# A change to a kernel

A Trainium2 kernel in raw Bass. Each change is traced through the code before it is run; then its result is given, and at the end why.

## The inputs

From the reference program:

~~~python
kernel_name = 'mk_gnn_preln_d4_gnn_r8_c592e9'
~~~

The reference program's inputs, by name, type and shape:

~~~text
x: float32 [2500, 256]
src: int32 [80000]
dst: int32 [80000]
edge_attr_256: float32 [80000, 256]
edge_type_8: int32 [80000]
L0_gnn_W_l: float32 [256, 256]
L0_gnn_W_r: float32 [256, 256]
L0_gnn_b_r: float32 [256]
L1_gnn_W1: float32 [256, 512]
L1_gnn_b1: float32 [512]
L1_gnn_bn_gamma: float32 [512]
L1_gnn_bn_beta: float32 [512]
L1_gnn_W2: float32 [512, 256]
L1_gnn_b2: float32 [256]
L1_gnn_ln_w: float32 [256]
L1_gnn_ln_b: float32 [256]
L1_gnn_gn_w: float32 [256]
L1_gnn_gn_b: float32 [256]
L1_gnn_gn_ms: float32 [256]
L2_gnn_weight: float32 [8, 256, 256]
L2_gnn_bias: float32 [256]
L3_gnn_W: float32 [256, 256]
L3_gnn_a_src: float32 [8, 32]
L3_gnn_a_dst: float32 [8, 32]
L3_gnn_gamma: float32 [256]
L3_gnn_beta: float32 [256]
~~~

## The kernel

This version passes the check below. Parts that the changes do not touch are left out, as marked.

~~~python
from contextlib import ExitStack
import concourse.bass as bass
from concourse import mybir
F32 = mybir.dt.float32
I32 = mybir.dt.int32
F16 = mybir.dt.float16
ALU = mybir.AluOpType
ACT = mybir.ActivationFunctionType
AX = mybir.AxisListType
def gnn_kernel(nc, a, out):
    N, D = a["x"].shape
    E = a["src"].shape[0]
    NW, WN = 20, 125
    GT, TE = 5, 128
    GE = GT * TE
    NG = E // GE
    RING = 5
    CHUNK = 5
    NCH = NG // CHUNK
    WF = WN + 2
    assert NW * WN == N and NG * GE == E and NG % RING == 0 and NG <= 128
    R = a["L2_gnn_weight"].shape[0]
    H, HD = a["L3_gnn_a_src"].shape
    DH = D + H
    CH = CHUNK * H
# ... lines 26 to 29 left out
    BIG = 1e30
# ... lines 31 to 33 left out
    with ExitStack() as ctx:
        def sb(name, shape, dt=F32):
            return ctx.enter_context(nc.sbuf_tensor(name, shape, dt))
        def sem(name):
# ... lines 38 to 47 stand in the diff
        h = sb("h", [WN, NW, D])
        acc = sb("acc", [WN, NW, DH])
        stats = sb("stats", [WN, NW, 6])
# ... lines 51 to 53 left out
        stage = sb("stage", [128, 2 * CHUNK * GT * DH])
        rows_att = stage[:].rearrange("p (r j c) -> p r j c", r=2 * CHUNK, j=GT)
        rows = stage[:, 0:RING * GT * DH].rearrange("p (r j c) -> p r j c", r=RING, j=GT)
        attr = stage[:, RING * GT * DH:RING * GT * (DH + D)].rearrange("p (r j c) -> p r j c", r=RING, j=GT)
        src_idx = sb("src_idx", [128, NG + 2 * CHUNK, GT], I32)
# ... lines 59 to 65 stand in the diff
        ones = sb("ones", [128, 128])
        hT = sb("hT", [128, KD, N])
        scratch = hT[:].rearrange("p k n -> p (k n)")
        onehot_t = scratch[0:WN, 0:GE]
        penalty = scratch[0:WN, GE:2 * GE]
# ... lines 71 to 75 left out
        pieces = stage[0:NG, 0:2 * DH].rearrange("p (t c) -> p t c", t=2)
        piece_sel = stage[0:NG, CHUNK * GT * DH:CHUNK * GT * DH + 2 * N].rearrange("p (t n) -> p t n", t=2)
        dst_k = sb("dst_k", [128, NG, GT])
# ... lines 79 to 82 left out
        s_dst_wide = sb("s_dst_wide", [WN, 2, 2 * CH - H])
        s_src_c = sb("s_src_c", [128, GT, CHUNK, H])
        neg_node = sb("neg_node", [WN, NW])
        piece_max = sb("piece_max", [CH, NCH, 2])
        edges_row = sb("edges_row", [H, NG, 3])
# ... lines 88 to 94 stand in the diff
        z1T = stage[:, 0:KH * N].rearrange("p (k n) -> p k n", k=KH)
        nodes_b = sb("nodes_b", [WN, 2, 2 * D])
        nodesT_b = sb("nodesT_b", [128, 2, 4 * WN])
        onehot = [sb("onehot", [128, GT, WF])[:],
# ... lines 99 to 107 left out
        split = w12[0:WF, 0:CHUNK * DH].rearrange("p (b c) -> p b c", b=CHUNK)
# ... lines 109 to 125 left out
        psum = ctx.enter_context(nc.psum_tensor("psum", [128, 8 * 512], F32))
        bank = [psum[:, 512 * i:512 * i + 512] for i in range(8)]
# ... lines 128 to 134 stand in the diff
        starts_g = stage[0:NG, 7 * GE:8 * GE + 1]
        span_f = sb("span_f", [NG, 6])
        bounds = sb("bounds", [128, NW + RING + 1])
        cmp = sb("cmp", [NG, 2, NW - 1])
        rank = sb("rank", [NG, 7])
        src_g, rel_g, pos_g, win_g, above, inside, order = (scratch[0:NG, GE * k:GE * k + GE] for k in range(7))
# ... lines 141 to 145 left out
        before = sb("before", [128, 128])
# ... lines 147 to 154 left out
        level, run, top = (moves_flat[0:CH, GE * k:GE * k + GE] for k in range(3))
# ... lines 156 to 159 left out
        s_flt, s_lists_t, s_lists = sem("lists_float"), sem("lists_transposed"), sem("lists_ready")
# ... lines 161 to 170 left out
        s_rows = [[sem(f"rows_gathered{l}_{b}") for b in range(RING)] for l in range(3)]
# ... lines 172 to 176 left out
        MM_BASE, EV_BASE = [0, NW, NW, NW + R // 2 * NW], [0, NW, 2 * NW, 2 * NW + R // 2 * NW]
        s_nb, s_nt, s_ntc, s_mm, s_ev = (sem(n) for n in
# ... lines 179 to 182 left out
        s_seen = sem("exponents_seen")
# ... lines 184 to 186 left out
        s_drow, s_pen3 = [sem(f"dst_row_loaded{b}") for b in range(CHUNK)], sem("penalties_loaded")
        s_sel, s_sdst, s_pre, s_lrelu, s_argc, s_expc, s_wt, s_wc, s_msgc = (
            sem(n) for n in ("node_sel_ready", "s_dst_spread", "scores_summed", "scores_leaky", "chunk_exponents", "chunk_exp",
                             "weights_turned", "weights_in_rows", "rows_weighted"))
        s_first, s_more, s_split, s_part = sem("group_summed_first"), sem("window_summed_more"), sem("pieces_split"), [sem(f"piece_written{b}") for b in range(CHUNK)]
        s_max_t, s_max_r, s_piece, s_arg2, s_exp2, s_w2, s_scaled, s_join, s_joined = (
# ... lines 193 to 199 left out
        s_pen, s_pent = sem("starts_ready"), sem("start_table_written")
# ... lines 201 to 206 left out
        def pairs(eng, step):
            for b in range(2):
                step(0, b, True)
            with eng.Fori(1, NW // 2) as i:
                for b in range(2):
                    step(i, b, False)
        def rings(eng, step):
# ... lines 214 to 225 stand in the diff
            first_visit(first)
            with eng.If(eng.snap(end - first) > 1):
                second = nc.s_assert_within(eng.snap(first + 1), 1, NW - 1, skip_runtime_bounds_check_because=why)
                with eng.Fori(second, end) as w:
                    further_visit(w)
        def each_window(eng, g, first_visit, further_visit, by=0):
            visits_of(eng, window_word(eng, g, by), first_visit, further_visit)
        def chunks(eng, step):
            with eng.Fori(0, NCH // 2) as i:
                for p in range(2):
                    step(2 * i + p, i, p, False)
            step(NCH - 1, NCH // 2, 0, True)
        def by_order(eng, when_unsorted, when_sorted):
            eng.wait_ge(s_order, 1)
# ... lines 240 to 246 left out
        class Visits:
            def __init__(self, eng, steps=1):
                self.most = steps * NG * NW + 1
                self.eng, self.reg = eng, eng.alloc_register(f"visits_{nc.next_id()}")
                eng.reg_mov(self.reg, 0)
            def next(self):
                self.eng.reg_add(self.reg, self.reg, 1)
                return self.now()
            def now(self):
                return self.eng.snap(self.reg, min_val=1, max_val=self.most)
# ... lines 257 to 260 left out
        def _(sp):
            for i, n in enumerate(("dst", "src", "edge_type_8")):
                sp.dma_start(raw[:, i, :], a[n].rearrange("(g e) -> g e", e=GE)).then_inc(s_edges, 16)
            sp.dma_start(x[:], a["x"].rearrange("(w p) d -> p w d", p=WN)).then_inc(s_x, 16)
# ... lines 265 to 275 left out
            loads += [(v2[:, i, :], a["L1_gnn_" + n].rearrange("(k p) -> p k", p=128))
                      for i, n in enumerate(("b2", "ln_w", "ln_b", "gn_w", "gn_b", "gn_ms"))]
            assert len(loads) == WEIGHT_LOADS
            with nc.allow_non_contiguous_dma("vectors of a few hundred elements"):
# ... lines 280 to 286 stand in the diff
            with nc.allow_non_contiguous_dma("three numbers a group"):
                sp.dma_start(edge_table, edges_of[:, 0:3]).then_inc(s_edge_t, 16)
            sp.wait_ge(s_edge_t, 16)
            sp.dma_start(edges_row[:].rearrange("p g t -> p (g t)"),
                         edge_table.rearrange("(a g) t -> a (g t)", a=1).broadcast_to([H, 3 * NG])).then_inc(s_edge_row, 16)
            sp.wait_ge(s_h[0], NW)
            sp.dma_start(h_table[0].rearrange("(w p) d -> p w d", p=WN), h[:]).then_inc(s_table[0], 16)
            sp.wait_ge(s_h[1], NW)
            sp.dma_start(h_table[1].rearrange("(w p) d -> p w d", p=WN), h[:]).then_inc(s_table[1], 16)
            attr_h = a["edge_attr_256"].rearrange("(g j p) d -> g p j d", j=GT, p=TE)
            for b in range(RING):
                sp.dma_start(attr[:, b, :, :], attr_h[b, :, :, :]).then_inc(s_attr[b], 16)
            with sp.Fori(0, NG // RING - 1) as i:
                for b in range(RING):
                    sp.wait_ge(s_add, RING * i + b + 1)
# ... lines 302 to 304 left out
            sp.wait_ge(s_z2p, KD * NC)
# ... lines 306 to 309 left out
            def store_xt(i, b, first):
                sp.wait_ge(s_ev, EV_BASE[2] + R // 2 * (2 * i + b + 1))
# ... lines 312 to 315 left out
            def store_hh(i, b, first):
                sp.wait_ge(s_ev, EV_BASE[3] + 2 * i + b + 1)
# ... lines 318 to 320 left out
            sp.wait_ge(s_x_new[3], 1)
            sp.dma_start(out.rearrange("(w p) d -> p w d", p=WN), x[:]).then_inc(s_out, 16)
            sp.wait_ge(s_out, 16)
        @block.gpsimd
        def _(pool):
            nc.gpsimd.memset(ident[:], 0.0)
# ... lines 327 to 332 stand in the diff
            nc.gpsimd.memset(base[:], 0.0)
            nc.gpsimd.iota(tile_iota, [[1, NG * GT]], base=0, channel_multiplier=0, allow_small_or_imprecise_dtypes=True)
            nc.gpsimd.iota(lane_iota, [[1, TE]], base=0, channel_multiplier=0, allow_small_or_imprecise_dtypes=True)
# ... lines 336 to 342 stand in the diff
            nc.gpsimd.affine_select(out=before[:], in_=before[:], compare_op=ALU.is_gt, fill=0.0, base=0,
                                    pattern=[[1, 128]], channel_multiplier=-1)
            nc.gpsimd.affine_select(out=ident[:], in_=ident[:], compare_op=ALU.not_equal, fill=1.0, base=0,
# ... lines 346 to 352 stand in the diff
                for s, n in written:
                    pool.wait_ge(s, n)
                def step(i, b):
                    pool.wait_ge(s_slot[l], RING * i + b + 1)
                    pool.sem_inc(s_begun, 1)
                    for j in range(GT):
                        pool.indirect_dma_start(rows[:, b, j, 0:width], None, table,
                                                bass.IndirectOffsetOnAxis(ap=slot[:, b, j:j + 1], axis=0)
                                                ).then_inc(s_rows[l][b], 16)
# ... lines 362 to 376 left out
            def gather_att(c, i, p, tail):
                for b in range(CHUNK):
                    pool.wait_ge(s_slot[3], CHUNK * c + b + 1)
                    pool.sem_inc(s_begun, 1)
# ... lines 381 to 386 left out
        def _(act):
# ... lines 388 to 394 left out
            def turned(l, blocks):
                def step(i, b, first):
                    act.wait_ge(s_nt, NT_BASE[l] + 2 * i + b + 1)
                    if not first:
                        act.wait_ge(s_mm, MM_BASE[l] + MM_STEPS[l] * (2 * i + b - 1))
                    nc.scalar.activation(nodesT_b[:, b, 0:blocks * WN], bank[b][:, 0:blocks * WN], ACT.Copy
                                         ).then_inc(s_ntc, 1)
# ... lines 402 to 448 left out
            def attention_unsorted():
                visits = Visits(act)
                def visit(w):
                    v = visits.next()
                    act.wait_ge(s_oht, v)
                    nc.scalar.activation(onehot_t[:, 0:4 * TE], bank[0][0:WN, :], ACT.Copy)
                    nc.scalar.activation(onehot_t[:, 4 * TE:], bank[1][0:WN, 0:TE], ACT.Copy).then_inc(s_ohtc, 1)
                    act.wait_ge(s_dec, v)
                    nc.scalar.activation(decay[:], decay[:], ACT.Exp).then_inc(s_dexp, 1)
                    act.wait_ge(s_arg, v)
                    nc.scalar.activation(weight[:], score[:], ACT.Exp).then_inc(s_exp, 1)
                with act.Fori(0, NG) as g:
                    each_window(act, g, visit, visit)
            def attention_sorted():
                visits = Visits(act)
                def load_dst(g, b):
                    act.dma_start(dst_rows[:, b, :], dst_table[bass.ds(g, 1), :].broadcast_to([WN, GE])).then_inc(s_drow[b], 16)
                def load_penalties(c):
                    for b in range(CHUNK):
                        act.dma_start(pen_att[H * b:H * b + H, :],
                                      start_table[bass.ds(CHUNK * c + b, 1), :].broadcast_to([H, GE + 1])).then_inc(s_pen3, 16)
                def select(b, word, loads):
                    act.wait_ge(s_drow[b], 16 * loads)
                    def visit(ahead):
                        def body(w):
                            v = visits.next()
                            act.wait_ge(s_sdst, act.snap(v + 1) if ahead else v)
                            nc.scalar.activation(s_dst_wide[:, b % 2, CH - H:CH], window(s_dst, w), ACT.Copy)
                            nc.scalar.activation(node_sel[:, b % 2, :], dst_rows[:, b, :], ACT.Abs, bias=neg_node[:, bass.ds(w, 1)])
                            act.drain()
                            nc.scalar.activation(node_sel[:, b % 2, :], node_sel[:, b % 2, :], ACT.Relu,
# ... lines 480 to 524 stand in the diff
                        act.dma_start(level2.rearrange("p (c b t) -> p c b t", b=CHUNK, t=2)[:, :, b, :],
                                      max_table[H * b:H * b + H, :].rearrange("p (c t) -> p c t", t=2)).then_inc(s_max_r, 16)
                act.wait_ge(s_arg2, 1)
# ... lines 528 to 534 left out
        def _(pe):
# ... lines 536 to 543 left out
            nc.tensor.transpose(bank[4][0:1, 0:NG], span_f[:, 2:3], ident[0:NG, 0:NG]).then_inc(s_lists_t, 1)
# ... lines 545 to 547 left out
            def turn(l, blocks):
                def step(i, b, first):
                    pe.wait_ge(s_nb, NB_BASE[l] + 2 * i + b + 1)
                    if not first:
                        pe.wait_ge(s_ntc, NTC_BASE[l] + 2 * i + b - 1)
                    for k in range(blocks):
                        last = nc.tensor.transpose(bank[b][:, WN * k:WN * k + WN], nodes_b[:, b, 128 * k:128 * k + 128],
                                                   ident[0:WN, 0:WN])
                    last.then_inc(s_nt, 1)
# ... lines 557 to 567 left out
            def sums(l, width, ready, after=lambda i, b: None):
                visits = Visits(pe)
                nc.tensor.matmul(bank[6][0:WN, 0:width], ident[:, 0:WN], zeros[:, 0:width], start=True, stop=True).then_inc(s_sum[l], 1)
                def step(i, b):
                    def visit(w):
                        pe.wait_ge(s_onehot[l], visits.next())
                        for j in range(GT):
                            last = nc.tensor.matmul(bank[6 + b % 2][0:WN, 0:width], onehot[b % 2][:, j, 0:WN], rows[:, b, j, 0:width],
                                                    start=(j == 0), stop=(j == GT - 1))
                        last.then_inc(s_sum[l], 1)
                    ready(i, b)
                    each_window(pe, RING * i + b, visit, visit, by=int(l == 2))
                    after(i, b)
# ... lines 581 to 592 left out
            def products0(i, b, first):
                pe.wait_ge(s_ntc, NTC_BASE[0] + 2 * i + b + 1)
                if not first:
                    pe.wait_ge(s_ev, EV_BASE[0] + 2 * i + b - 1)
# ... lines 597 to 609 left out
            pe.wait_ge(s_ev, EV_BASE[0] + NW)
            permute(lambda k: ident[:], lambda o, n: zeros[:, 0:n], True, False).then_inc(s_turned, 1)
# ... lines 612 to 617 left out
            permute(lambda k: ident[:], lambda o, n: zeros[:, 0:n], False, True).then_inc(s_turned, 1)
# ... lines 619 to 647 left out
            def out_back(i, b, first):
                pe.wait_ge(s_ob, 2 * i + b + 1)
                if not first:
                    pe.wait_ge(s_ev, EV_BASE[1] + 2 * i + b - 1)
# ... lines 652 to 656 left out
            def products2(i, b, first):
                pe.wait_ge(s_ntc, NTC_BASE[2] + 2 * i + b + 1)
                for q in range(R // 2):
                    if not (first and b == 0):
                        pe.wait_ge(s_ev, EV_BASE[2] + R // 2 * (2 * i + b - 1) + q + 1)
# ... lines 662 to 669 left out
            nc.tensor.transpose(bank[6][0:1, 0:NG], span_f[:, 2:3], ident[0:NG, 0:NG]).then_inc(s_lists_t, 1)
            pe.wait_ge(s_lists, 2)
            sums(2, D, lambda i, b: pe.wait_ge(s_rows[2][b], 16 * GT * (i + 1)))
            def products3(i, b, first):
                pe.wait_ge(s_ntc, NTC_BASE[3] + 2 * i + b + 1)
                if not first:
                    pe.wait_ge(s_ev, EV_BASE[3] + 2 * i + b - 1)
# ... lines 677 to 681 left out
            def attention_unsorted():
                visits, tiles = Visits(pe), Visits(pe, GT)
                def group(b, p):
                    def visit(w):
# ... lines 686 to 690 left out
                        for j in range(GT):
                            pe.wait_ge(s_diag, tiles.next())
# ... lines 693 to 710 left out
            def attention_sorted():
                visits, spreads = Visits(pe), Visits(pe)
                def spread_s_dst(b, word):
                    def visit(first):
                        def body(w):
                            pe.wait_ge(s_sel, spreads.next())
                            for lo, hi in ((0, 512), (512, GE)):
                                last = nc.tensor.matmul(pre[:, lo:hi],
                                                        s_dst_wide[:, b % 2, CH - H - H * b:2 * CH - H - H * b],
                                                        node_sel[:, b % 2, lo:hi], start=first, stop=False)
# ... lines 721 to 759 stand in the diff
                    last = nc.tensor.transpose(second[:, t, :], run2.rearrange("p (g t) -> p g t", t=2)[:, :, t], ident[0:H, 0:H])
                last.then_inc(s_w2, 1)
# ... lines 762 to 771 left out
        def _(dve):
# ... lines 773 to 777 left out
            V.memset(flt[:, 3, GE - 1:GE], 1.0).then_inc(s_flt, 1)
# ... lines 779 to 787 left out
            V.tensor_scalar(starts_g[:, 1:GE], flt[:, 3, 0:GE - 1], -BIG, None, ALU.mult).then_inc(s_pen, 1)
# ... lines 789 to 791 left out
            def span(windows):
# ... lines 793 to 797 left out
                V.tensor_scalar(rank[:, 2:3], rank[:, 1:2], 1.0, 32.0, ALU.add, ALU.mult)
                dve.drain()
                V.tensor_tensor(span_f[:, 2:3], rank[:, 2:3], rank[:, 0:1], ALU.add)
                dve.drain()
# ... lines 802 to 815 stand in the diff
                node = order
            V.tensor_copy(span_f[:, 2:3], span_f[:, 2:3]).then_inc(s_flt, 1)
            dve.wait_ge(s_lists_t, 1)
            for i, t in enumerate((dst_f, src_idx, dst_k)):
                for j in range(GT):
# ... lines 821 to 827 stand in the diff
            V.tensor_reduce(unsorted[:, 0:1], seq[0:1, 2, :], AX.X, ALU.max)
            dve.drain()
# ... lines 830 to 852 left out
            def fill_slot(idx, g, b, l):
                V.tensor_copy(slot[:, b, :], idx[:, bass.ds(g, 1), :].rearrange("p g j -> p (g j)")).then_inc(s_slot[l], 1)
            def onehots(g, w, l, q, nodes=dst_f):
                V.scalar_tensor_tensor(onehot[q][:, :, 0:WN],
# ... lines 857 to 859 left out
                                       ALU.subtract, ALU.is_equal).then_inc(s_onehot[l], 1)
            def onehots_att(g, w, q, nodes, width):
                V.scalar_tensor_tensor(onehot[q][:, :, 0:width],
                                       nodes[:, bass.ds(g, 1), :].rearrange("p g (j n) -> p (g j) n", n=1).broadcast_to([128, GT, width]),
                                       bounds[:, bass.ds(w, 1)],
                                       lane_att[:, 0:width].rearrange("p (j n) -> p j n", j=1).broadcast_to([128, GT, width]),
                                       ALU.subtract, ALU.is_equal).then_inc(s_onehot[3], 1)
            def window_register():
                reg = dve.alloc_register(f"window_{nc.next_id()}")
# ... lines 869 to 872 left out
            def hold(reg, w):
                dve.reg_add(reg, dve.snap(w), 0)
            def sums(l, width, idx, before, after=lambda i, b: None):
                for b in range(RING - 1):
                    fill_slot(idx, b, b, l)
                visits, pending = Visits(dve), window_register()
# ... lines 879 to 881 left out
                def add_pending(b):
                    w = held(pending)
                    dve.drain()
                    dve.wait_ge(s_sum[l], visits.now())
                    V.tensor_tensor(acc[:, bass.ds(w, 1), 0:width].rearrange("p w d -> p (w d)"),
                                    acc[:, bass.ds(w, 1), 0:width].rearrange("p w d -> p (w d)"),
                                    bank[6 + b % 2][0:WN, 0:width], ALU.add)
                def step(i, b):
                    g = RING * i + b
                    last = ring_before(b)
                    before(i, b)
                    def first_visit(w):
                        visits.next()
                        if last % 2 != b % 2:
                            onehots(g, w, l, b % 2, nodes)
                            add_pending(last)
                        else:
                            add_pending(last)
                            onehots(g, w, l, b % 2, nodes)
                        hold(pending, w)
                        fill_slot(idx, g + RING - 1, last, l)
                    def further_visit(w):
                        visits.next()
                        add_pending(b)
                        onehots(g, w, l, b % 2, nodes)
                        hold(pending, w)
                    each_window(dve, g, first_visit, further_visit, by=int(l == 2))
                    after(i, b)
# ... lines 910 to 926 left out
            V.tensor_tensor(share[:], reach[:, 0:NW], reach[:, 1:NW + 1], ALU.subtract).then_inc(s_share, 1)
# ... lines 928 to 972 left out
            V.tensor_copy(inside, pos_g).then_inc(s_digits, 1)
# ... lines 974 to 990 left out
            def take0(i, b, first):
                w = 2 * i + b
                dve.wait_ge(s_mm, MM_BASE[0] + w + 1)
                V.tensor_tensor(prod[:, b, :], bank[2 + b][0:WN, 0:D], bias0[:], ALU.add).then_inc(s_ev, 1)
# ... lines 995 to 1055 left out
            V.tensor_tensor(sc1[:, 1, :], v1[:, 2, :], sc1[:, 1, :], ALU.subtract).then_inc(s_bn, 1)
# ... lines 1057 to 1108 left out
            V.tensor_tensor(t2[:, 7, :], t2[:, 7, :], t2[:, 1, :], ALU.subtract).then_inc(s_fin, 1)
            def take1(i, b, first):
                w = 2 * i + b
                dve.wait_ge(s_obt, w + 1)
                V.tensor_tensor(prod[:, b, :], bank[2 + b][0:WN, 0:D], window(h, w), ALU.add).then_inc(s_ev, 1)
# ... lines 1114 to 1119 left out
            def stage_h(l):
                def step(i, b, first):
                    dve.wait_ge(s_h[l], 2 * i + b + 1)
                    if not first:
                        dve.wait_ge(s_nt, NT_BASE[l] + 2 * i + b - 1)
                    V.tensor_copy(nodes_b[:, b, 0:D], window(h, 2 * i + b)).then_inc(s_nb, 1)
                return step
            def take2(i, b, first):
                if not first:
                    dve.wait_ge(s_xt[b], 16 * i)
                for q in range(R // 2):
                    dve.wait_ge(s_mm, MM_BASE[2] + R // 2 * (2 * i + b) + q + 1)
                    V.tensor_copy(xt_out[:, b, 2 * D * q:2 * D * q + 2 * D], bank[2 + q][0:WN, :]).then_inc(s_ev, 1)
# ... lines 1133 to 1149 left out
            dve.drain()
            span(offset[0:NG, 1:NW])
# ... lines 1152 to 1158 stand in the diff
            V.tensor_tensor(acc[:, :, 0:D], acc[:, :, 0:D], bias_rel[:].rearrange("p (a d) -> p a d", a=1).broadcast_to([WN, NW, D]),
                            ALU.add)
# ... lines 1161 to 1166 left out
            def take3(i, b, first):
# ... lines 1168 to 1177 left out
                V.tensor_reduce(hh_out[:, b, D:DH], prod[:, 0, :].rearrange("p (h d) -> p h d", h=H), AX.X, ALU.add
                                ).then_inc(s_ev, 1)
# ... lines 1180 to 1187 left out
            def attention_unsorted():
                visits, tiles = Visits(dve), Visits(dve, GT)
                V.memset(run_max[:], -BIG)
                dve.drain()
                def group(c, p, i):
                    def run_group(b):
                        g = CHUNK * c + b
                        rows_b = rows_att[:, bass.ds(b + CHUNK * p, 1), :, :].rearrange("p r j c -> p (r j) c")
                        def visit(w):
                            v = visits.next()
                            mine = acc[:, bass.ds(w, 1), :].rearrange("p w d -> p (w d)")
# ... lines 1199 to 1202 left out
                            for j in range(GT):
# ... lines 1204 to 1207 left out
                                dve.wait_ge(s_spread, tiles.next())
# ... lines 1209 to 1225 left out
                            V.tensor_tensor(decay[:], window(run_max, w), node_ref[:, H:2 * H], ALU.subtract).then_inc(s_dec, 1)
# ... lines 1227 to 1252 left out
                        V.tensor_copy(slot[:, bass.ds(b + CHUNK * p, 1), :].rearrange("p g j -> p (g j)"),
                                      src_idx[:, bass.ds(g + 2 * CHUNK, 1), :].rearrange("p g j -> p (g j)")).then_inc(s_slot[3], 1)
                    return run_group
                def step(c, i, p, tail):
                    with dve.Fori(0, CHUNK) as b:
                        group(c, p, i)(b)
                chunks(dve, step)
# ... lines 1260 to 1274 stand in the diff
                    n = level_.shape[1]
                    V.tensor_tensor_scan(run_, penalties[:, 0:n], level_, -BIG, ALU.add, ALU.max)
# ... lines 1277 to 1284 stand in the diff
                    V.tensor_tensor(level, pre, level, ALU.max).then_inc(s_lrelu, 1)
                    dve.drain()
                    dve.wait_ge(s_pen3, 16 * CHUNK * (c + 1))
                    maxima(pen_att, level, run, top)
# ... lines 1289 to 1317 stand in the diff
                V.tensor_tensor(node_of(all_nodes), bounds[0:NG, 0:NW].rearrange("p (w n) -> p w n", n=1).broadcast_to([NG, NW, WN]),
                                lanes[0:NG, 0:WN].rearrange("p (w n) -> p w n", w=1).broadcast_to([NG, NW, WN]), ALU.add)
# ... lines 1320 to 1324 left out
                V.tensor_tensor(top2, level2, top2, ALU.subtract).then_inc(s_arg2, 1)
                dve.wait_ge(s_piece, 16)
# ... lines 1327 to 1330 left out
                V.tensor_tensor(pieces[:, :, D:DH], pieces[:, :, D:DH], second, ALU.mult).then_inc(s_scaled, 1)
                def join(i, b, first):
                    w = 2 * i + b
                    dve.wait_ge(s_join, w + 1)
                    mine = acc[:, bass.ds(w, 1), :].rearrange("p w d -> p (w d)")
                    V.tensor_tensor(mine, mine, bank[5 + b][0:WN, 0:DH], ALU.add).then_inc(s_joined, 1)
# ... lines 1337 to 1387 left out
~~~

## The check

Each version is built for the chip and then run in the instruction-level simulator with its race detector on. The run must end, and the outputs must be finite and agree with the reference within bounds. A version can fail by a data race, a semaphore race, a deadlock, NaN or inf, wrong values, a read of memory that it has not written, or a refusal by the build. The simulator fills memory that was never written with NaN and refuses most reads of bytes that still belong to an earlier tile.

## Change 1, to the kernel above

~~~diff
--- before.py
+++ after.py
@@ -38,10 +38,10 @@
             return ctx.enter_context(nc.semaphore(name))
         h_table = [nc.dram_tensor(f"h_table{l}", (N, D), F32, kind="Internal").ap() for l in range(2)]
         xt_table = nc.dram_tensor("xt_table", (R * N, D), F32, kind="Internal").ap()
-        start_table = nc.dram_tensor("start_table", (NG, GE + 1), F32, kind="Internal").ap()
+        start_table = nc.dram_tensor("start_table", (NG + CHUNK, GE + 1), F32, kind="Internal").ap()
         dst_table = nc.dram_tensor("dst_table", (NG + CHUNK, GE), F32, kind="Internal").ap()
         edge_table = nc.dram_tensor("edge_table", (NG, 3), F32, kind="Internal").ap()
-        part_table = nc.dram_tensor("part_table", (NG, 2 * DH), F32, kind="Internal").ap()
+        part_table = nc.dram_tensor("part_table", (NG + CHUNK, 2 * DH), F32, kind="Internal").ap()
         max_table = nc.dram_tensor("max_table", (CH, 2 * NCH), F32, kind="Internal").ap()
         hh_table = nc.dram_tensor("hh_table", (N, DH), F32, kind="Internal").ap()
         x = sb("x", [WN, NW, D])
@@ -59,7 +59,7 @@
         rel_idx = sb("rel_idx", [128, NG + RING, GT], I32)
         dst_f = sb("dst_f", [128, NG, GT])
         slot = sb("slot", [128, 2 * CHUNK, GT], I32)
-        spans = sb("spans", [1, 2, NG], I32)
+        spans = sb("spans", [1, 2, NG + CHUNK], I32)
         src_f = sb("src_f", [128, NG, GT])
         lanes = sb("lanes", [128, WF])
         ident = sb("ident", [128, 128])
@@ -88,7 +88,7 @@
         edge_pen = sb("edge_pen", [H, 2 * NG + 1])
         unsorted = sb("unsorted", [1, 4])
         unsorted_i = sb("unsorted_i", [1, 1], I32)
-        edges_of = sb("edges_of", [NG, 5])
+        edges_of = sb("edges_of", [NG, 3])
         run_max = sb("run_max", [WN, NW, H])
         decay = sb("decay", [WN, H])
         weight = sb("weight", [128, GT, H])
@@ -128,7 +128,8 @@
         lane_of = bank[5][:, 0:WN]
         lane_att = bank[7][:, 0:WF]
         pre = psum[0:CH, 0:GE]
-        weight_at = bank[4][:, 0:GT * CH].rearrange("p (j b h) -> p j b h", j=GT, b=CHUNK)
+        weight_bank = [bank[2], bank[4]]
+        weight_at = [t[:, 0:GT * CH].rearrange("p (j b h) -> p j b h", j=GT, b=CHUNK) for t in weight_bank]
         second = psum[0:NG, 2048:2048 + 2 * H].rearrange("p (t h) -> p t h", t=2)
         raw = stage[0:NG, 0:3 * GE].bitcast(I32).rearrange("p (a e) -> p a e", a=3)
         flt = stage[0:NG, 3 * GE:7 * GE].rearrange("p (a e) -> p a e", a=4)
@@ -214,12 +215,28 @@
             with eng.Fori(0, NG // RING) as i:
                 for b in range(RING):
                     step(i, b)
-        def window_word(eng, g, by=0):
-            word = eng.value_load(spans[0:1, by, bass.ds(g, 1)], min_val=0, max_val=32 * NW + NW - 1)
+        def decoded(eng, word):
             why = "the list holds windows of nodes"
             first = nc.s_assert_within(eng.snap(word & 31), 0, NW - 1, skip_runtime_bounds_check_because=why)
             end = nc.s_assert_within(eng.snap((word >> 5) & 31), 1, NW, skip_runtime_bounds_check_because=why)
             return first, end
+        def word_of(eng, g, by=0):
+            return eng.value_load(spans[0:1, by, bass.ds(g, 1)], min_val=0, max_val=32 * NW + NW - 1)
+        def window_word(eng, g, by=0):
+            return decoded(eng, word_of(eng, g, by))
+        class Words:
+            def __init__(self, eng):
+                self.eng = eng
+                self.regs = [[eng.alloc_register(f"word_{nc.next_id()}") for _ in range(CHUNK)] for _ in range(2)]
+                for half in self.regs:
+                    for reg in half:
+                        eng.reg_mov(reg, 0)
+            def load(self, c, p):
+                for b in range(CHUNK):
+                    word = word_of(self.eng, CHUNK * c + b)
+                    self.eng.reg_add(self.regs[p][b], self.eng.snap(word), 0)
+            def of(self, p, b):
+                return decoded(self.eng, self.eng.snap(self.regs[p][b], min_val=0, max_val=32 * NW + NW - 1))
         def visits_of(eng, first_end, first_visit, further_visit):
             first, end = first_end
             why = "the list holds windows of nodes"
@@ -280,7 +297,8 @@
                 for dst, src in loads:
                     sp.dma_start(dst, src).then_inc(s_w, 16)
             sp.wait_ge(s_pen, 1)
-            sp.dma_start(start_table, starts_g).then_inc(s_pent, 16)
+            sp.dma_start(start_table[0:NG, :], starts_g).then_inc(s_pent, 16)
+            sp.dma_start(start_table[NG:NG + CHUNK, :], starts_g[0:CHUNK, :]).then_inc(s_pent, 16)
             sp.dma_start(dst_table[0:NG, :], flt[:, 0, :]).then_inc(s_dst_t, 16)
             sp.dma_start(dst_table[NG:NG + CHUNK, :], flt[0:CHUNK, 0, :]).then_inc(s_dst_t, 16)
             sp.wait_ge(s_flt, 2)
@@ -327,6 +345,7 @@
             nc.gpsimd.memset(ones[:], 1.0)
             nc.gpsimd.memset(src_idx[:, NG:, :], 0)
             nc.gpsimd.memset(rel_idx[:, NG:, :], 0)
+            nc.gpsimd.memset(spans[:, :, NG:], 0)
             nc.gpsimd.memset(zeros[:], 0.0)
             nc.gpsimd.iota(place_of_group[:], [[GE - 1, 2]], base=0, channel_multiplier=GE, allow_small_or_imprecise_dtypes=True)
             nc.gpsimd.memset(before[:], 1.0)
@@ -336,7 +355,7 @@
             nc.gpsimd.iota(bounds[:], [[WN, NW + RING + 1]], base=0, channel_multiplier=0, allow_small_or_imprecise_dtypes=True)
             nc.gpsimd.iota(lanes[:, 0:WN], [[1, WN]], base=0, channel_multiplier=0, allow_small_or_imprecise_dtypes=True)
             for t in range(2):
-                nc.gpsimd.memset(lanes[:, WN + t:WN + t + 1], WN + t + 0.5)
+                nc.gpsimd.memset(lanes[:, WN + t:WN + t + 1], (BIG, -BIG)[t])
             nc.gpsimd.iota(neg_node[:], [[-WN, NW]], base=0, channel_multiplier=-1, allow_small_or_imprecise_dtypes=True)
             nc.gpsimd.memset(s_dst_wide[:], 0.0)
             pool.drain()
@@ -346,7 +365,7 @@
                                     pattern=[[-1, 128]], channel_multiplier=1).then_inc(s_const, 1)
             nc.gpsimd.memset(acc[:], 0.0).then_inc(s_zero[0], 1)
             pool.wait_ge(s_lists, 1)
-            pool.wait_ge(s_pent, 16)
+            pool.wait_ge(s_pent, 32)
             pool.wait_ge(s_dst_t, 32)
             nc.gpsimd.memset(rows[:, :, :, D:D + 1], 1.0).then_inc(s_zero[0], 1)
             def gathers(l, table, width, written):
@@ -480,45 +499,54 @@
                                                  bias=ones[0:WN, 0:1], scale=-1.0).then_inc(s_sel, 1)
                         return body
                     visits_of(act, word, visit(b == 0), visit(True))
-                def take_split(c, b):
-                    act.wait_ge(s_first, CHUNK * c + b + 1)
-                    act.wait_ge(s_part[b], 16 * (c + 1))
-                    nc.scalar.activation(split[96:WF, b, :], bank[5 + b % 2][96:WF, 0:DH], ACT.Copy).then_inc(s_split, 1)
-                    act.wait_ge(s_split, CHUNK * c + b + 1)
-                    act.dma_start(part_table[bass.ds(CHUNK * c + b, 1), :].rearrange("a (t c) -> (a t) c", t=2),
+                def store_piece(c, b):
+                    act.dma_start(part_table[bass.ds(CHUNK * c + CHUNK + b, 1), :].rearrange("a (t c) -> (a t) c", t=2),
                                   split[WN:WF, b, :]).then_inc(s_part[b], 16)
-                act.wait_ge(s_ev, EV_BASE[3] + NW)
-                for b in range(CHUNK):
-                    act.sem_inc(s_part[b], 16)
-                    load_dst(b, b)
-                load_penalties(0)
-                for b in range(CHUNK):
-                    select(b, window_word(act, b), 1)
-                    act.wait_ge(s_sel, visits.now())
-                    load_dst(CHUNK + b, b)
-                def step(c, i, p, tail):
-                    words = None if tail else [window_word(act, CHUNK * c + CHUNK + b) for b in range(CHUNK)]
+                def scores(c, i, p):
                     act.wait_ge(s_half[p], 16 * GT * CHUNK * (i + 1))
                     nc.scalar.activation(s_src_c[:], rows_att[:, CHUNK * p:CHUNK * p + CHUNK, :, D:DH].rearrange("p b j h -> p j b h"),
                                          ACT.Copy).then_inc(s_srcc, 1)
+                    words.load(c + 1, 1 - p)
                     act.wait_ge(s_argc, c + 1)
                     nc.scalar.activation(run, top, ACT.Exp).then_inc(s_expc, 1)
-                    if not tail:
-                        load_penalties(c + 1)
+                    load_penalties(c + 1)
+                words = Words(act)
+                act.wait_ge(s_ev, EV_BASE[3] + NW)
+                for b in range(CHUNK - 2):
+                    act.sem_inc(s_part[b], 16)
+                for b in range(CHUNK):
+                    load_dst(b, b)
+                load_penalties(0)
+                words.load(0, 0)
+                for b in range(CHUNK):
+                    select(b, words.of(0, b), 1)
+                    act.wait_ge(s_sel, visits.now())
+                    load_dst(CHUNK + b, b)
+                scores(0, 0, 0)
+                def step(c, i, p, tail):
                     act.wait_ge(s_wt, c + 1)
                     nc.scalar.activation(rows_att[:, CHUNK * p:CHUNK * p + CHUNK, :, D:DH].rearrange("p b j h -> p j b h"),
-                                         weight_at, ACT.Copy).then_inc(s_wc, 1)
-                    for b in range(CHUNK):
-                        take_split(c, b)
-                        if not tail:
-                            select(b, words[b], c + 2)
+                                         weight_at[p], ACT.Copy).then_inc(s_wc, 1)
+                    if not tail:
+                        for b in range(CHUNK):
+                            select(b, words.of(1 - p, b), c + 2)
                             act.wait_ge(s_sel, visits.now())
                             load_dst(CHUNK * c + 2 * CHUNK + b, b)
+                        scores(c + 1, i + p, 1 - p)
+                    act.wait_ge(s_split, CHUNK * c + CHUNK - 2)
+                    act.sem_inc(s_seen, 1)
+                    for b in (CHUNK - 2, CHUNK - 1):
+                        store_piece(c - 1, b)
+                    for b in range(CHUNK - 2):
+                        store_piece(c, b)
                 chunks(act, step)
+                act.wait_ge(s_split, NG)
+                for b in (CHUNK - 2, CHUNK - 1):
+                    store_piece(NCH - 1, b)
                 act.dma_start(max_table, piece_max[:].rearrange("p c t -> p (c t)")).then_inc(s_max_t, 16)
                 for b in range(CHUNK):
                     act.wait_ge(s_part[b], 16 * (NCH + 1))
-                act.dma_start(pieces.rearrange("p t c -> p (t c)"), part_table).then_inc(s_piece, 16)
+                act.dma_start(pieces.rearrange("p t c -> p (t c)"), part_table[CHUNK:CHUNK + NG, :]).then_inc(s_piece, 16)
                 act.wait_ge(s_max_t, 16)
                 with nc.allow_non_contiguous_dma("pairs of maxima"):
                     for b in range(CHUNK):
@@ -721,39 +749,46 @@
                             last.then_inc(s_sdst, 1)
                         return body
                     visits_of(pe, word, visit(b == 0), visit(False))
-                def sum_group(b, p, word, c):
+                def sum_group(c, p, b):
+                    q = (CHUNK * p + b) % 2
                     def visit(done):
                         def body(w):
                             pe.wait_ge(s_onehot[3], visits.next())
                             for j in range(GT):
-                                last = nc.tensor.matmul(bank[5 + b % 2][0:WF, 0:DH], onehot[b % 2][:, j, :], rows_att[:, CHUNK * p + b, j, :],
+                                last = nc.tensor.matmul(bank[5 + q][0:WF, 0:DH], onehot[q][:, j, :], rows_att[:, CHUNK * p + b, j, :],
                                                         start=(j == 0), stop=(j == GT - 1))
                             last.then_inc(done, 1)
                         return body
                     pe.wait_ge(s_msgc, CHUNK * c + b + 1)
-                    visits_of(pe, word, visit(s_first), visit(s_more))
-                pe.sem_inc(s_sdst, 2)
-                pe.sem_inc(s_more, 1)
-                for b in range(CHUNK):
-                    spread_s_dst(b, window_word(pe, b))
-                def step(c, i, p, tail):
-                    words = [window_word(pe, CHUNK * c + b) for b in range(CHUNK)]
-                    ahead = None if tail else [window_word(pe, CHUNK * c + CHUNK + b) for b in range(CHUNK)]
+                    visits_of(pe, words.of(p, b), visit(s_first), visit(s_more))
+                def add_s_src(c):
                     pe.wait_ge(s_srcc, c + 1)
                     for j in range(GT):
                         last = nc.tensor.matmul(pre[:, TE * j:TE * j + TE], s_src_c[:, j, :, :].rearrange("p b h -> p (b h)"), ident[:],
                                                 start=False, stop=(j >= 3))
                     last.then_inc(s_pre, 1)
+                words = Words(pe)
+                words.load(0, 0)
+                pe.sem_inc(s_sdst, 2)
+                pe.sem_inc(s_more, 1)
+                for b in range(CHUNK):
+                    spread_s_dst(b, words.of(0, b))
+                add_s_src(0)
+                def step(c, i, p, tail):
+                    words.load(c + 1, 1 - p)
                     pe.wait_ge(s_expc, c + 1)
                     pe.sem_inc(s_seen, 1)
                     for j in range(GT):
-                        last = nc.tensor.transpose(bank[4][:, CH * j:CH * j + CH], run[:, TE * j:TE * j + TE], ident[0:CH, 0:CH])
+                        last = nc.tensor.transpose(weight_bank[p][:, CH * j:CH * j + CH], run[:, TE * j:TE * j + TE], ident[0:CH, 0:CH])
                     last.then_inc(s_wt, 1)
                     pe.wait_ge(s_lrelu, c + 1)
-                    for b in range(CHUNK):
-                        sum_group(b, p, words[b], c)
+                    for b, spread in enumerate(((0, 1), (2, 3), (4,), (), ())):
+                        sum_group(c, p, b)
                         if not tail:
-                            spread_s_dst(b, ahead[b])
+                            for k in spread:
+                                spread_s_dst(k, words.of(1 - p, k))
+                            if 4 in spread:
+                                add_s_src(c + 1)
                 chunks(pe, step)
                 pe.wait_ge(s_exp2, 1)
                 for t in range(2):
@@ -802,14 +837,12 @@
             span(bounds[0:NG, 1:NW])
             V.tensor_copy(edges_of[:, 0:2], span_f[:, 0:2])
             V.tensor_copy(edges_of[:, 2:3], rank[:, 6:7])
-            V.tensor_scalar(edges_of[:, 3:4], rank[:, 0:1], float(WN), WN + 0.5, ALU.mult, ALU.add)
-            V.tensor_scalar(edges_of[:, 4:5], rank[:, 0:1], float(WN), WN + 1.5, ALU.mult, ALU.add)
             dve.drain()
             node = flt[:, 0, :]
             for t in range(2):
                 V.tensor_scalar(above, node, edges_of[:, t:t + 1], None, ALU.is_equal)
                 dve.drain()
-                V.scalar_tensor_tensor(inside, node, edges_of[:, 3 + t:4 + t], above, ALU.subtract, ALU.mult)
+                V.scalar_tensor_tensor(inside, node, (BIG, -BIG)[t], above, ALU.subtract, ALU.mult)
                 dve.drain()
                 V.tensor_tensor((order, flt[:, 3, :])[t], node, inside, ALU.subtract)
                 dve.drain()
@@ -821,7 +854,7 @@
                     q = i * GT + j
                     V.tensor_copy(t[:, 0:NG, j], bank[q // 4][:, 128 * (q % 4):128 * (q % 4) + NG])
             dve.wait_ge(s_lists_t, 2)
-            V.tensor_copy(spans[0:1, 0, :], bank[4][0:1, 0:NG]).then_inc(s_lists, 1)
+            V.tensor_copy(spans[0:1, 0, 0:NG], bank[4][0:1, 0:NG]).then_inc(s_lists, 1)
             dve.wait_ge(s_edge_row, 16)
             seq = edges_row[:].rearrange("p g t -> p t g")
             V.tensor_tensor(edge_pen[0:1, 0:NG - 1], seq[0:1, 1, 0:NG - 1], seq[0:1, 0, 1:NG], ALU.is_gt)
@@ -1152,7 +1185,7 @@
             V.tensor_copy(span_f[:, 0:1], span_f[:, 0:1]).then_inc(s_flt, 1)
             staged_and_taken(stage_h(2), take2)
             dve.wait_ge(s_lists_t, 3)
-            V.tensor_copy(spans[0:1, 1, :], bank[6][0:1, 0:NG]).then_inc(s_lists, 1)
+            V.tensor_copy(spans[0:1, 1, 0:NG], bank[6][0:1, 0:NG]).then_inc(s_lists, 1)
             dve.wait_ge(s_lists, 2)
             sums(2, D, rel_idx, lambda i, b: None)
             dve.drain()
@@ -1260,15 +1293,21 @@
             def attention_sorted():
                 visits, more, pending = Visits(dve), Visits(dve), window_register()
                 more.next()
-                def add_pending(g, b):
+                def add_pending(c, b, p, closing):
+                    q = (CHUNK * p + b) % 2
                     w = held(pending)
                     seen = more.now()
-                    done = dve.snap(g + 1)
+                    done, stored = dve.snap(CHUNK * c + b + 1), dve.snap(16 * (c + 1))
                     dve.drain()
-                    dve.wait_ge(s_split, done)
+                    dve.wait_ge(s_first, done)
                     dve.wait_ge(s_more, seen)
                     mine = acc[:, bass.ds(w, 1), :].rearrange("p w d -> p (w d)")
-                    V.tensor_tensor(mine, mine, bank[5 + b % 2][0:WN, 0:DH], ALU.add)
+                    V.tensor_tensor(mine, mine, bank[5 + q][0:WN, 0:DH], ALU.add)
+                    dve.wait_ge(s_part[b], stored)
+                    last = V.tensor_copy(split[96:WF, b, :], bank[5 + q][96:WF, 0:DH])
+                    if closing:
+                        last.then_inc(s_split, 1)
+                        fill_slot(src_idx, CHUNK * c + b + 2 * CHUNK, CHUNK * p + b, 3)
                 def backwards(t):
                     return t[:, ::-1]
                 def maxima(penalties, level_, run_, top_):
@@ -1277,8 +1316,7 @@
                     dve.drain()
                     V.tensor_tensor_scan(backwards(top_), backwards(penalties[:, 1:n + 1]), backwards(run_), -BIG, ALU.add, ALU.max)
                     dve.drain()
-                def step(c, i, p, tail):
-                    words = [window_word(dve, CHUNK * c + b) for b in range(CHUNK)]
+                def scores(c):
                     dve.wait_ge(s_pre, c + 1)
                     V.tensor_scalar(level, pre, SLOPE, None, ALU.mult)
                     dve.drain()
@@ -1289,29 +1327,44 @@
                     V.tensor_copy(piece_max[:, bass.ds(c, 1), :].rearrange("p c t -> p (c t)"), top[:, ::GE - 1])
                     dve.drain()
                     V.tensor_tensor(top, level, top, ALU.subtract).then_inc(s_argc, 1)
+                words = Words(dve)
+                words.load(0, 0)
+                scores(0)
+                def group(c, p, b, before):
+                    q = (CHUNK * p + b) % 2
+                    def first_visit(w):
+                        onehots_att(CHUNK * c + b, w, q, dst_k, WF)
+                        if b == 0:
+                            dve.wait_ge(s_wc, c + 1)
+                        mine = rows_att[:, CHUNK * p + b, :, 0:D].rearrange("p j (h d) -> p j h d", h=H)
+                        V.tensor_tensor(mine, mine,
+                                        weight_at[p][:, :, b, :].rearrange("p j (h e) -> p j h e", e=1).broadcast_to([128, GT, H, HD]),
+                                        ALU.mult).then_inc(s_msgc, 1)
+                        if before:
+                            add_pending(*before, True)
+                        hold(pending, w)
+                    def further_visit(w):
+                        add_pending(c, b, p, False)
+                        more.next()
+                        onehots_att(CHUNK * c + b, w, q, dst_k, WF)
+                        hold(pending, w)
+                    visits_of(dve, words.of(p, b), first_visit, further_visit)
+                def step(c, i, p, before, tail):
                     for b in range(CHUNK):
-                        g = CHUNK * c + b
-                        def first_visit(w):
-                            onehots_att(g, w, b % 2, dst_k, WF)
-                            if b == 0:
-                                dve.wait_ge(s_wc, c + 1)
-                            mine = rows_att[:, CHUNK * p + b, :, 0:D].rearrange("p j (h d) -> p j h d", h=H)
-                            V.tensor_tensor(mine, mine,
-                                            weight_at[:, :, b, :].rearrange("p j (h e) -> p j h e", e=1).broadcast_to([128, GT, H, HD]),
-                                            ALU.mult).then_inc(s_msgc, 1)
-                            if b:
-                                add_pending(g - 1, b - 1)
-                                fill_slot(src_idx, g - 1 + 2 * CHUNK, CHUNK * p + b - 1, 3)
-                            hold(pending, w)
-                        def further_visit(w):
-                            add_pending(g, b)
-                            more.next()
-                            onehots_att(g, w, b % 2, dst_k, WF)
-                            hold(pending, w)
-                        visits_of(dve, words[b], first_visit, further_visit)
-                    add_pending(CHUNK * c + CHUNK - 1, CHUNK - 1)
-                    fill_slot(src_idx, CHUNK * c + CHUNK - 1 + 2 * CHUNK, CHUNK * p + CHUNK - 1, 3)
-                chunks(dve, step)
+                        group(c, p, b, before)
+                        before = (c, b, p)
+                        if b == 2 and not tail:
+                            add_pending(*before, True)
+                            before = None
+                            words.load(c + 1, 1 - p)
+                            scores(c + 1)
+                step(0, 0, 0, None, False)
+                with dve.Fori(0, NCH // 2 - 1) as i:
+                    step(2 * i + 1, i, 1, (2 * i, CHUNK - 1, 0), False)
+                    step(2 * i + 2, i, 0, (2 * i + 1, CHUNK - 1, 1), False)
+                step(NCH - 2, NCH // 2 - 1, 1, (NCH - 3, CHUNK - 1, 0), False)
+                step(NCH - 1, NCH // 2, 0, (NCH - 2, CHUNK - 1, 1), True)
+                add_pending(NCH - 1, CHUNK - 1, 0, True)
                 node_of = lambda t: t.rearrange("p (w n) -> p w n", w=NW)
                 for b in range(CHUNK):
                     dve.wait_ge(s_drow[b], 16 * (NCH + 1))
~~~

### Trace

1. Hunks in order.
- Tables: `start_table` and `part_table` grow to NG+CHUNK rows. `spans` grows to NG+CHUNK columns. `edges_of` shrinks to 3 columns.
- `weight_at` becomes a pair over banks 2 and 4.
- `window_word` is divided and a `Words` class with ten registers appears.
- sp: the start table is stored by two DMAs, so `s_pent` reaches 32.
- pool: memset of the `spans` tail, sentinels ±BIG in `lanes`, wait of 32.
- ACT: `take_split` goes. `store_piece`, `scores` and a new order of `s_part` and `s_split` appear.
- PE: parity q, `add_s_src`, spreads spaced (0,1), (2,3), (4).
- DVE: sentinels by BIG, narrowed `spans` writes, split copy in `add_pending`, `scores(c+1)` after group 2, and the chunk loop peeled.

2. Sentinels. `inside` = (node - BIG)*above. With above=1, node-BIG rounds to -BIG and node+BIG rounds to BIG. With above=0 it is a zero and node stays. For t=1, node+BIG gives BIG, and node-BIG gives -BIG. A node already BIG does not match `edges_of[:,1:2]`; (BIG+BIG)*0 is 0, with no overflow, since 2e30 is finite. In `onehots_att`, BIG minus a bound of at most 2375 is still BIG and equals the lane. So rows 125 and 126 now match in every window visit, not only the first. Does that count a piece twice? `split` is overwritten by each visit's copy, and each matmul series restarts with `start=(j == 0)`, so every copy has the same full sum. The lines that fill bank 7 from `lanes` are left out; they must carry BIG exactly.

3. Bounds of the loads ahead. `words.load(c + 1, 1 - p)` at c=NCH-1 reads spans NG..NG+4. The pool memset writes them before the drain and the `s_const` increment. These words are never decoded. `load_penalties(c + 1)` in `scores(NCH-1)` reads rows NG..NG+4 of `start_table`, which the second sp DMA writes. Pool waits 32, the whole of both DMAs, so the count is not ambiguous. DVE's `src_idx` index reaches NG+9, inside NG+2*CHUNK.

4. Register words. ACT loads (0,0), then `scores(0,0,0)` loads (1,1). Step 0 selects with `of(1, b)`, then `scores(1,0,1)` loads (2,0). PE uses `of(p)` for sums and `of(1-p)` for spreads. DVE loads 1-p after group 2, while groups 3 and 4 use p. Values come through `snap`, so none is stale.

5. `s_part` for b=0..2: start 16, chunk c's store makes 16(c+2), and DVE at chunk c waits for 16(c+1), which needs store c-1. For b=3,4 there is no starting increment, but step 0 issues `store_piece(-1, b)`, giving 16. Step c's store of c-1 gives 16(c+1), which is what DVE waits for. Total: b=0..2 is 16+16·NCH; b=3,4 is 16·NCH+16. Both meet the last wait 16*(NCH+1). At most one store per b is in flight, since each needs `s_split`, which follows DVE's wait.

6. The dummy store reads `split[WN:WF, 3..4]` before DVE wrote it. `split` lies in `w12`, a weight buffer by its name; its load is left out. Destination rows are 3 and 4, and the final read takes rows from CHUNK on, so the values do not matter. DVE writes b=3 only after this DMA completes (16). The index 5(c-1)+5+b has minimum 3.

7. Is there a cycle at step c? ACT needs `s_wt`, copies weights, then selects. DVE group 0 passes `s_wc` and closes (c-1,4), which lets Pool gather the last group of chunk c+1. PE sums 0, spreads 0 and 1, sums 1, spreads 2 and 3, sums 2, spreads 4, then needs `s_srcc` c+2. ACT gives this after `s_half`, whose slots were filled by the closings of chunk c-1. DVE closes (c,2), then `scores(c+1)` waits `s_pre` c+2 and gives `s_argc`. ACT goes on, sees `s_split` ≥ 5c+3, and stores 3 and 4 of c-1. Only then does DVE need `s_part[3]`. No cycle. Tail: group 3's first visit closes (c,2) before any wait on `s_part[3]`, so ACT's wait is met.

8. ACT select against PE spread: `s_sdst` starts at 2. Select b=0 waits v+1, all earlier spreads done; chunk c's spreads are complete by then. Later b waits v, one visit behind. PE reaches those spreads without needing an ACT step beyond the selects.

9. PSUM. Group g uses bank 5+(g mod 2), since q=(5p+b)%2 and p is c's parity. PE's first matmul of g waits `s_msgc`, issued after DVE closed g-2, including the split read. A further visit puts `add_pending` before `onehots_att`. For `pre` (banks 0,1), PE spreads c+1 after `s_lrelu` ≥ c+1, DVE's last read. Bank 2 or 4 for chunk c+1 was last read by DVE in chunk c-1, before `scores(c+1)`, which precedes `s_expc` c+2. In the Trainium skill's PSUM page, `first_mm` clears one bank only, so the interleaved sums leave `pre`'s bits alone. DVE reading bank[p] while ACT reads bank[1-p] does not collide.

10. `run` and `top`: DVE rewrites them in `scores(c+1)` after `s_wc` c+1, hence after PE's transposes and ACT's Exp. `s_src_c` is rewritten after `s_wt`, hence after PE read it. `pen_att` is reloaded after `s_argc`, and `s_pen3` rises in separate rounds.

11. Same-engine hazards on DVE: `dve.drain()` opens each `add_pending`, so the `acc` add and the split copy follow the earlier ones. The copy starts at partition 96 and takes one PSUM input of 31 partitions in fp32. That is legal. DVE's peeled loop covers c=0, 1..NCH-3, NCH-2, NCH-1 with the right `before`; `add_pending(NCH-1, 4, 0, True)` closes the last group, so `s_split` reaches NG.

12. Leftover DMA: `load_penalties(NCH)` is never waited for. DVE afterwards waits only `s_drow`. If `pen_att` shares bytes with a buffer used in the closing part, that would be a race; its allocation is left out. `s_seen` now gets increments from PE and ACT; no wait on it is printed.

13. Weighing: semaphores, parities and table bounds all agree. What remains lies in unseen lines: the place of `pen_att`, exact passage of BIG, and the supply of registers. The riskiest new access is the dummy read and later rewrite of `split`, closed by `dve.wait_ge(s_part[b], stored)`. A pass is the forecast, with a race on `pen_att` second.

Verdict before the run: it passes the check (chance of passing: 77 in 100).

### Result

The version failed with a semaphore race.

~~~text
SemaphoreRace: The program ends on core 0 but no engine of the core is ordered after these semaphore increments. Wait for each on core 0 before the program ends (a plain Pool drain also waits for Pool's own DMAs):
  semaphore $189 penalties_loaded: Activation (I-2808) (incremented it to 2016), Activation (I-2813) (incremented it to 2032), Activation (I-2818) (incremented it to 2048), 1 more, and last Activation (I-2828) (incremented it to 2080)
~~~

## Trying a fix

Step 12 found it: `load_penalties(NCH)` has no waiter. The five increments of `penalties_loaded` from 2016 to 2080 are round 26, so NCH is 25; DVE's last wait counts 2000. Skipping that load would mean peeling the runtime loop, so DVE must wait for it after the last group.

~~~diff
--- before.py
+++ after.py
@@ -1366,4 +1366,5 @@
                 step(NCH - 1, NCH // 2, 0, (NCH - 2, CHUNK - 1, 1), True)
                 add_pending(NCH - 1, CHUNK - 1, 0, True)
+                dve.wait_ge(s_pen3, 16 * CHUNK * (NCH + 1))
                 node_of = lambda t: t.rearrange("p (w n) -> p w n", w=NW)
                 for b in range(CHUNK):
~~~

The new wait asks for 16*5*26 = 2080, exactly the total of all rounds, so DVE is ordered after all five named increments. ACT issues the last round once it sees `s_argc` NCH, which DVE gives before this wait, so no cycle arises. Later DVE work also follows the load into `pen_att`. The remaining risk is a second fault that the end-of-program report hid, such as one in unprinted lines. Chance of passing: 88 in 100.

The patched version passed the check.

The run confirms that a wait for 2080 clears the report; the patched version was not run on a chip. The patch cures the fault and keeps the extra loads. "so DVE must wait" is too strong: ACT, which issues the loads, could wait after `chunks(act, step)`. Nor would skipping "mean peeling the runtime loop", since `eng.If` in `visits_of` shows a runtime guard. DVE's closing part now starts only after the unused loads.

## Why change 1 failed

The rule comes from the message: each of these DMA increments must have an engine of the core ordered after it before the program ends. Before the change the load stood under `if not tail:`, so the last one was for chunk 24, and DVE's wait in that chunk counted it. The new `scores` has no such guard, so its call for chunk 24 also loads for chunk 25, which does not exist.

Harm on a chip is unclear. The Trainium skill's DMA page says that completion is not in order per issuing engine.

The trace in hindsight. Step 12 asked only whether `pen_att` shares bytes with another buffer, and did not treat the unawaited increments as a fault in themselves. Step 13's "semaphores, parities and table bounds all agree" contradicts it, and ranks the leftover as a possible memory race only.

Step 3 showed that the rows of the extra read exist and are written; that settles the source, not the completion.

Step 8 has a smaller slip. Its "Later b waits v" holds only for the first visit of a group: `visit(True)` makes every further visit wait for v+1. `s_sdst` starts at 2, so a wait for v means that v-2 spreads are done and only the visit just before may be open, which fits the two buffers of `b % 2`. A further visit uses the same buffer again and needs v-1 spreads done. This changes no verdict.

Step 12's "DVE afterwards waits only `s_drow`" is also false: the closing part prints waits on `s_piece` and `s_join` too. None of them is on `s_pen3`.

The byte-sharing race of step 12 has no support in the failing run's message. The pass of the patched version does not rule it out, because the new wait puts DVE's closing work after the loads.

To carry over. When a change makes a DMA run more often, for instance for an iteration past the end, compare the semaphore's final total with the largest value that any engine waits for. A surplus fails this check, even if the loaded data is never used, unless something else orders an engine after those increments, as a plain Pool drain does for Pool's own DMAs.
